# A change to a kernel

A Trainium2 kernel in raw Bass. Each change is traced through the code before it is run; then its result is given, and at the end why.

## The inputs

From the reference program:

~~~python
kernel_name = 'mk_vit_tower_postln_d1_tok_img256_r4_991035'
~~~

The reference program's inputs, by name, type and shape:

~~~text
x: float32 [16, 3, 128, 128]
L0_tok_conv_w: float32 [64, 3, 16, 16]
L0_tok_conv_b: float32 [64]
L0_tok_ln_w: float32 [64]
L0_tok_ln_b: float32 [64]
L0_tok_qkv_w: float32 [192, 64]
L0_tok_qkv_b: float32 [192]
L0_tok_proj_w: float32 [64, 64]
L0_tok_proj_b: float32 [64]
L0_tok_ff_w1: float32 [256, 64]
L0_tok_ff_b1: float32 [256]
L0_tok_ff_w2: float32 [64, 256]
L0_tok_ff_b2: float32 [64]
L0_attn_Wq: float32 [64, 64]
L0_attn_bq: float32 [64]
L0_attn_Wk: float32 [64, 64]
L0_attn_bk: float32 [64]
L0_attn_Wv: float32 [64, 64]
L0_attn_bv: float32 [64]
L0_attn_beta: float32 [2]
L0_ffn_ln1_w: float32 [64]
L0_ffn_ln2_w: float32 [64]
L0_ffn_wq: float32 [64, 64]
L0_ffn_wk: float32 [32, 64]
L0_ffn_wv: float32 [32, 64]
L0_ffn_wo: float32 [64, 64]
L0_ffn_router_w: float32 [8, 64]
L0_ffn_w1: float32 [8, 170, 64]
L0_ffn_w2: float32 [8, 64, 170]
L0_ffn_w3: float32 [8, 170, 64]
~~~

## The kernel

This version passes the check below. Parts that the changes do not touch are left out, as marked.

~~~python
import math
from contextlib import ExitStack
import concourse.bass as bass
from concourse import mybir
ALU = mybir.AluOpType
ACT = mybir.ActivationFunctionType
AX = mybir.AxisListType.X
F32 = mybir.dt.float32
F32R = mybir.dt.float32r
BF16 = mybir.dt.bfloat16
P = 128
B, C, IMG, PATCH = 16, 3, 128, 16
GRID = IMG // PATCH
N = GRID * GRID
D = 64
HALF = 64
COLS = B * N * D // P
HC = COLS // 2
KCH = C * PATCH * PATCH // P
W8 = B // 2
HEADS, HD = 8, 8
SLOTS = HEADS // 2
FF = 256
FH, FHD, FKV = 4, 16, 2
NE, HID = 8, 170
REST = HID - P
PER_REST = P // REST
RESTS = -(-NE // PER_REST)
CH = RESTS + NE
# ... lines 30 to 32 left out
        return range(chunk * PER_REST, min((chunk + 1) * PER_REST, NE))
    return range(chunk - RESTS, chunk - RESTS + 1)
DOWN_AT = [D * n for n in range(CH + 1)]
# ... lines 36 to 41 stand in the diff
PACK_C = dict(aq=P, ak=P, av=P, abq=1, abk=1, abv=D, beta=2, cosines=2 * N,
              fq=P, fq_turned=P, fk=P, fk_turned=P, fv=2 * FKV * FHD, fo=P, router=NE, rope_cos=N, rope_sin=N,
              causal=2 * N, fhead_mask=FH // 2, rank=NE, ln1=1, pick=2 * NE, pick_rest=2 * RESTS * PER_REST)
PACK_D = dict(up=2 * CH * P)
PACK_E = dict(down=DOWN_AT[CH])
def width(pack):
    return sum(pack.values())
def columns(pack, name):
    at = 0
    for key, n in pack.items():
        if key == name:
# ... lines 53 to 59 stand in the diff
        made = {}
        def sem(name):
            if name not in made:
                made[name] = ctx.enter_context(nc.semaphore(name))
            return made[name]
        idle_bf = sb("idle_bf", [P, 512], BF16)
        PS = ctx.enter_context(nc.psum_tensor("PS", [P, 8, 512], F32))
# ... lines 67 to 72 left out
        down_w = sb("down_w", [P, DOWN_AT[CH]])
        def a(name):
            return A[:, columns(PACK_A, name)]
        def b(name):
            return Bp[:, columns(PACK_B, name)]
        def c(name):
            return Cp[:, columns(PACK_C, name)]
# ... lines 80 to 87 stand in the diff
        squares = sb("squares", [P, COLS])
        normed = sb("normed", [P, COLS])
        sq_sums = sb("sq_sums", [P, 8])
        std = sb("std", [P, 8])
        rstd = sb("rstd", [P, 8])
# ... lines 93 to 95 left out
        minus_half = sb("minus_half", [P, 8])
# ... lines 97 to 112 left out
        attended = sb("attended", [P, COLS])
        bias = sb("bias", [P, N])
# ... lines 115 to 126 left out
        h4 = sb("h4", [P, COLS])
# ... lines 128 to 132 left out
        vo3 = sb("vo3", [P, 2, W8, FKV, 2, FHD + 1])
        k3_heads = shared_x[:, 0:W8 * 2 * N].rearrange("q (w h n) -> q w h n", w=W8, h=2)
        causal_bf = sb("causal_bf", [P, 8 * N], BF16)
# ... lines 136 to 146 stand in the diff
        hh = shared_h[:, 0:CH * 2 * COLS].rearrange("q (c s t) -> q c s t", c=CH, s=2)
        small = {k: sb("r_" + k, [P, 8, NE]) for k in
                 ("logits", "shift", "silu_minus", "silu_plus", "over_plus", "minus_exp", "rank1", "below1", "others", "more", "rank2",
                  "below2", "below", "chosen", "weights")}
# ... lines 151 to 153 left out
        route_rows = sb("route_rows", [P, COLS], F32R)
        pick = sb("pick", [P, NE, P], F32R)
        pick_rest = sb("pick_rest", [P, 2 * RESTS, PER_REST * REST], F32R)
        spread_w = up_w[:, 0:4 * COLS].rearrange("q (k c) -> q k c", k=4)
# ... lines 158 to 162 left out
        def const(value):
            n = CONSTS.index(value)
            return consts[:, n:n + 1]
        def tiles(t):
            return t[:, :].rearrange("q (t d) -> q t d", d=D)
        def half(t, g):
            return t[:, g * HC:(g + 1) * HC]
        def vo_part(h2, p, g):
            return vo[HALF * h2:HALF * h2 + HALF, p, 4 * g:4 * g + 4, :, h2, 0:HD]
        def vo3_part(h2, p, g):
            return vo3[HALF * h2:HALF * h2 + HALF, p, 4 * g:4 * g + 4, :, h2, 0:FHD]
        SCORE_BANKS = (6, 2)
# ... lines 175 to 184 stand in the diff
        PARTS_AT = 5
        ROUTE_AT = 6
        ROUTE_TURN = 2 * CH - 2
        CENTRED_BANKS = (6, 7)
        QKV_BANKS = ((0, 1, 4), (6, 7, 5))
        FFN1_BANKS = (6, 1)
# ... lines 191 to 203 stand in the diff
            rows = out.rearrange("(s u p) n d -> s (p n) u d", s=2, p=2)
            for g in range(2):
                sp.wait_ge(sem("out_normed"), g + 1)
                sp.dma_start(rows[0][:, 2 * g:2 * g + 2], tiles(out_sb).rearrange("q (u s) d -> q u s d", s=2)[:, 2 * g:2 * g + 2, 0])\
                    .then_inc(sem("stored"), 16)
            sp.wait_ge(sem("stored"), 64)
        @block.tensor
        def _(pe):
            mm, tp = nc.tensor.matmul, nc.tensor.transpose
            ident = a("ident")
# ... lines 214 to 228 stand in the diff
                for u in (2 * g, 2 * g + 1):
                    t = mm(PS[:, CENTRED_BANKS[g], (u % 2) * P:(u % 2 + 1) * P], emb[:, u * P:(u + 1) * P], a("centring"),
                           start=True, stop=True)
                t.then_inc(sem("emb_centred"), 1)
# ... lines 233 to 253 left out
            def values(src, w, wide, bank, g):
                for u in (2 * g, 2 * g + 1):
                    at = (u % 2) * 2 * wide
                    t = mm(PS[:, bank, at:at + 2 * wide], src[:, u * P:(u + 1) * P], w, start=True, stop=True)
                return t
            def queries_keys_values1(g):
                q_bank, k_bank, v_bank = QKV_BANKS[g]
                pe.wait_ge(sem(f"f1_ready{g}"), 1)
                mm(PS[:, q_bank, 0:HC], b("wq"), half(f1, g), start=True, stop=True).then_inc(sem("q1_mm"), 1)
                mm(PS[:, k_bank, 0:HC], b("wk"), half(f1, g), start=True, stop=True).then_inc(sem("k1_mm"), 1)
                values(f1, b("wv"), D, v_bank, g).then_inc(sem("v1_mm"), 1)
            def scores1(w):
                if w % 4 == 0:
                    pe.wait_ge(sem("q1_act"), w // 4 + 1)
                    pe.wait_ge(sem("k1_act"), w // 4 + 1)
                    pe.wait_ge(sem("k1_dve"), 3 * (w // 4 + 1))
                if w >= 2:
                    pe.wait_ge(sem("att1_shifted"), w - 1)
                if w == 2:
                    pe.wait_ge(sem("q1_act"), 2)
                    pe.wait_ge(sem("kf_ready"), 2)
                for s in range(2):
                    r = slice(HALF * s, HALF * s + HALF)
                    t = mm(PS[:, SCORE_BANKS[w % 2] + s, 0:HC], q_groups[r, w].rearrange("q h n -> q (h n)"),
                           k_slots[r, w].rearrange("q h n -> q (h n)"), start=True, stop=True)
                t.then_inc(sem("att1_scores"), 1)
            def turn1(w):
                pe.wait_ge(sem("att1_shifted"), w + 1)
                if w >= 2:
                    pe.wait_ge(sem("att1_probs"), w - 1)
                for ch in range(4):
                    t = tp(PS[:, w % 2, ch * P:(ch + 1) * P], shifted[:, w % 2, ch * P:(ch + 1) * P], ident)
                t.then_inc(sem("att1_turned"), 1)
            def mix1(w):
                if w % 4 == 0:
                    pe.wait_ge(sem("v1_act"), w // 4 + 1)
                    pe.wait_ge(sem("v1_dve"), w // 4 + 1)
                pe.wait_ge(sem("att1_probs"), w + 1)
                wide = 2 * (HD + 1)
                for s in range(2):
                    r = slice(HALF * s, HALF * s + HALF)
                    for ch in range(4):
                        at = ((w % 4) * 4 + ch) * wide
                        col = (2 * s + ch % 2) * P + (ch // 2) * HALF
                        t = mm(PS[r, 4 + w // 4, at:at + wide], probs[:, w % 2, col:col + HALF],
                               vo[:, w % 2, (w // 2) * 2 + s, ch].rearrange("q e d -> q (e d)"), start=True, stop=True)
                t.then_inc(sem("att1_mixed"), 1)
            def mixed_to_features(name, bank, g):
                pe.wait_ge(sem(name + "_divided"), g + 1)
                for w in range(4 * g, 4 * g + 4):
                    for s in range(2):
                        r = slice(HALF * s, HALF * s + HALF)
                        t = mm(PS[r, bank, (w % 4) * N:(w % 4 + 1) * N], on[r, w, :], ident[r, r], start=True, stop=True)
                t.then_inc(sem(name + "_back"), 1)
            def project1(g):
                pe.wait_ge(sem("att1_ready"), g + 1)
                mm(PS[:, 2 + g, 0:HC], b("proj"), half(attended, g),
# ... lines 311 to 347 stand in the diff
            stay_awake(2, 6)
            turn1(W8 - 1)
            mix1(W8 - 2)
            mixed_to_features("att1", 0, 0)
            mix1(W8 - 1)
# ... lines 353 to 366 left out
            for g in range(2):
                pe.wait_ge(sem("h3_ready"), g + 1)
                cols = slice(g * HC, (g + 1) * HC)
                mm(PS[:, 4 * g, 0:HC], c("aq"), h3[:, cols], start=True, stop=True).then_inc(sem("q2_mm"), 1)
                mm(PS[:, 4 * g + 1, 0:HC], c("ak"), h3[:, cols], start=True, stop=True).then_inc(sem("k2_mm"), 1)
# ... lines 372 to 393 left out
            for g in range(2):
                pe.wait_ge(sem("v2_ready"), g + 1)
                pe.wait_ge(sem("att2_probs"), g + 1)
                for u in (2 * g, 2 * g + 1):
                    for s in range(2):
                        for p in range(2):
                            r = slice(HALF * p, HALF * p + HALF)
                            at = ((u % 2) * 2 + s) * (D + 1)
# ... lines 402 to 418 left out
            def scores3(g, hg):
# ... lines 420 to 422 left out
                for w in range(4 * g, 4 * g + 4):
                    for s in range(2):
                        rows = slice(HALF * s + 32 * hg, HALF * s + 32 * hg + 32)
# ... lines 426 to 436 left out
            def mix3(i):
# ... lines 438 to 442 left out
                for w in range(4 * g, 4 * g + 4):
                    for s in range(2):
                        r = slice(HALF * s, HALF * s + HALF)
                        at = ((w % 4) * FKV + ch) * wide
# ... lines 447 to 503 left out
                pe.wait_ge(sem("xf_ready0"), g + 1)
                pe.wait_ge(sem("xf_ready1"), g + 1)
            pe.wait_ge(sem("up_split"), 3)
# ... lines 507 to 513 stand in the diff
                    router_products()
                if n == ROUTE_TURN:
                    routes_to_rows()
                if n >= UPBUF:
                    pe.wait_ge(sem("hh_ready"), n - UPBUF + 1)
                moving = xf[:, g].rearrange("q s c -> q (s c)")
                for v in range(2):
                    at = (2 * ch + v) * P
                    up = PS[:, UP_BANKS[n % UPBUF][v], :]
                    mm(up, up_hi[:, at:at + P], moving, start=True, stop=False)
                    mm(up, up_lo[:, at:at + P], moving, start=False, stop=True).then_inc(sem("up_mm"), 1)
            def expert_down(e, bank, tok):
                pe.wait_ge(sem("hh_ready"), CH + RESTS + e + 1)
                ch = RESTS + e
                for s in range(2):
                    t = mm(PS[HALF * s:HALF * s + HALF, bank, tok], down_w[:, DOWN_AT[ch]:DOWN_AT[ch] + D], hh[:, ch, s, tok],
                           start=True, stop=True)
                t.then_inc(sem("down_mm"), 1)
            def rests_down(g):
                pe.wait_ge(sem("expert_weighted"), 5 + g)
                tok = slice(g * HC, (g + 1) * HC)
                for ch in range(RESTS):
                    for s in range(2):
                        t = mm(PS[HALF * s:HALF * s + HALF, REST_BANKS[g], tok], down_w[:, DOWN_AT[ch]:DOWN_AT[ch] + D], hh[:, ch, s, tok],
                               start=(ch == 0), stop=(ch == RESTS - 1))
# ... lines 539 to 556 stand in the diff
                           start=False, stop=True, skip_group_check=True)
                return t
            pe.wait_ge(sem("route_rows_made"), 1)
            pe.wait_ge(sem("masks_made"), 3)
# ... lines 561 to 594 stand in the diff
            spread_routes(6)
            spread_routes(7)
            pe.wait_ge(sem("expert_weighted"), 3)
            expert_down(6, DOWN_BANKS[6], every)
            rests_down(0)
            rests_down(1)
            pe.wait_ge(sem("expert_weighted"), 4)
            expert_down(7, DOWN_BANKS[7], every)
# ... lines 603 to 609 stand in the diff
        def _(act):
            f = nc.scalar.activation
            def bring_table(func):
                f(table_use[:, :], const(1.0), func)
# ... lines 614 to 618 left out
            def squares_of(name, ready, count, src):
                for g in range(2):
                    act.wait_ge(sem(ready), count[g])
                    f(half(squares, g), half(src, g), ACT.Square).then_inc(sem(name + "_squared"), 1)
            def gelus(name, u_banks, g):
                act.wait_ge(sem(name + "_up"), g + 1)
                for m in range(2):
                    f(hidden[:, m, :, g * HC:(g + 1) * HC],
# ... lines 627 to 633 stand in the diff
            act.wait_ge(sem("pack_a_loaded"), 16)
# ... lines 635 to 645 stand in the diff
                    t = f(q_groups[:, 4 * g:4 * g + 4, h, :], PS[:, QKV_BANKS[g][0], 0:HC].rearrange("q (w n) -> q w n", n=N), ACT.Identity,
                          scale=b("group_mask")[:, h:h + 1], bias=b("bq")[:, h:h + 1])
                t.then_inc(sem("q1_act"), 1)
            def last_slot1(g):
                act.wait_ge(sem("kf_ready"), g + 1)
                f(k_slots[:, 4 * g:4 * g + 4, SLOTS - 1, :], half(kf, g).rearrange("q (w n) -> q w n", n=N), ACT.Copy,
                  scale=b("slot_mask")[:, SLOTS - 1:SLOTS]).then_inc(sem("k1_act"), 1)
# ... lines 653 to 665 left out
            for w in range(W8):
# ... lines 667 to 669 left out
                f(probs[:, w % 2, :], PS[:, w % 2, :], ACT.Exp, scale=scale1).then_inc(sem("att1_probs"), 1)
# ... lines 671 to 676 left out
            for g in range(2):
                act.wait_ge(sem("att1_back"), g + 1)
                f(half(attended, g), PS[:, g, 0:HC], ACT.Copy).then_inc(sem("att1_ready"), 1)
# ... lines 680 to 692 left out
            for g in range(2):
                at = slice(4 * g, 4 * g + 4)
# ... lines 695 to 725 left out
            def squares3(g):
                act.wait_ge(sem("fo_mm"), g + 1)
                f(half(squares, g), PS[:, 4 * g, 0:HC], ACT.Square, scale=float(D) ** -0.5).then_inc(sem("rms2_squared"), 1)
# ... lines 729 to 732 left out
            def turned_copy(g):
                act.wait_ge(sem("parts_turned"), g + 1)
                f(xf[:, g, 1, :], PS[:, TURNED_BANKS[1][g], 0:HC], ACT.Copy).then_inc(sem("xf_ready1"), 1)
# ... lines 736 to 749 left out
            for n in range(2 * CH):
                act.wait_ge(sem("up_mm"), 2 * n + 1)
                if n >= UPBUF:
                    act.wait_ge(sem("hh_ready"), n - UPBUF + 1)
# ... lines 754 to 758 left out
                if n == ROUTE_AT + 2:
                    act.wait_ge(sem("logits_read"), 1)
                    f(small["silu_plus"][:, :, :], small["shift"][:, :, :], ACT.Silu, scale=-1.0, bias=const(1.0))\
                        .then_inc(sem("router_silu"), 1)
                if n == ROUTE_AT + 3:
                    f(small["silu_minus"][:, :, :], small["shift"][:, :, :], ACT.Silu, bias=const(-1.0))\
                        .then_inc(sem("router_silu"), 1)
# ... lines 766 to 778 stand in the diff
            rows = out.rearrange("(s u p) n d -> s (p n) u d", s=2, p=2)
            for g in range(2):
                act.wait_ge(sem("out_normed"), g + 1)
                act.dma_start(rows[1][:, 2 * g:2 * g + 2], tiles(out_sb).rearrange("q (u s) d -> q u s d", s=2)[:, 2 * g:2 * g + 2, 1])\
                    .then_inc(sem("stored"), 16)
        @block.gpsimd
        def _(pool):
            g_ = nc.gpsimd
            g_.memset(idle_bf[:, :], 0.0).then_inc(sem("idle_made"), 1)
# ... lines 788 to 792 left out
            g_.memset(vo[:, :, :, :, :, :], 0.0).then_inc(sem("vo_set"), 1)
            for h2_ in range(2):
                pool.wait_ge(sem("vo_set"), h2_ + 1)
                g_.memset(vo[HALF * h2_:HALF * h2_ + HALF, :, :, :, h2_, HD:HD + 1], 1.0).then_inc(sem("vo_set"), 1)
            pool.wait_ge(sem("vo_set"), 3)
            g_.memset(vo3[:, :, :, :, :, :], 0.0).then_inc(sem("vo_set"), 1)
            for h2_ in range(2):
# ... lines 800 to 811 stand in the diff
            pool.wait_ge(sem("up_split"), 1)
            g_.tensor_copy(up_hi[:, :], up_w[:, :]).then_inc(sem("up_split"), 1)
            pool.wait_ge(sem("up_split"), 2)
            g_.tensor_tensor(up_lo[:, :], up_w[:, :], up_hi[:, :].bitcast(F32), ALU.subtract).then_inc(sem("up_split"), 1)
            pool.wait_ge(sem("pack_c_loaded"), 16)
            g_.tensor_scalar(router_s[:, :], c("router"), a("ln2"), None, ALU.mult).then_inc(sem("router_made"), 1)
            pool.wait_ge(sem("router_made"), 1)
            g_.tensor_copy(router_parts[:, 0], router_s[:, :]).then_inc(sem("router_made"), 1)
# ... lines 820 to 822 left out
            g_.tensor_copy(causal_bf[:, :].rearrange("q (t n) -> q t n", t=4),
                           c("causal").unsqueeze(1).to_broadcast([P, 4, 2 * N])).then_inc(sem("masks_made"), 1)
            g_.tensor_copy(ident_bf[:, :], a("ident")).then_inc(sem("masks_made"), 1)
            for g in range(2):
                pool.wait_ge(sem("rope_q"), g + 1)
                g_.tensor_tensor(half(q3, g), half(rope[:, 2], g), half(rope[:, 3], g), ALU.add).then_inc(sem("q3_ready"), 1)
            for g in range(2):
                at = slice(4 * g, 4 * g + 4)
                pool.wait_ge(sem("rms2_sq_sum"), g + 1)
                g_.tensor_scalar(std_rms[:, at], sq_sums[:, at], EPS_RMS, None, ALU.add).then_inc(sem("rms2_above"), 1)
                pool.wait_ge(sem("rms2_above"), g + 1)
                g_.tensor_tensor(rstd_rms[:, at], std_rms[:, at], minus_half[:, at], ALU.pow).then_inc(sem("rms2_rstd"), 1)
# ... lines 835 to 866 left out
        def _(ve):
            v = nc.vector
            def block_sums(name, w, n):
                v.reduce_sum(means[:, 0:n], w.rearrange("q (n d) -> q n d", d=D), AX).then_inc(sem(name + "_sum"), 1)
# ... lines 871 to 878 left out
            def sum_squares(name, g):
                ve.wait_ge(sem(name + "_squared"), g + 1)
                v.reduce_sum(sq_sums[:, 4 * g:4 * g + 4], tiles(squares)[:, 4 * g:4 * g + 4], AX)\
                    .then_inc(sem(name + "_sq_sum"), 1)
            def invert(name, g, dst, src):
                ts = slice(4 * g, 4 * g + 4)
                ve.wait_ge(sem(name + "_std"), g + 1)
                v.reciprocal(dst[:, ts], src[:, ts]).then_inc(sem(name + "_rstd"), 1)
            def scale(name, g, dst, src, by):
                ts = slice(4 * g, 4 * g + 4)
# ... lines 889 to 891 left out
            def normalised0(g):
                ts = slice(4 * g, 4 * g + 4)
                ve.wait_ge(sem("ln0_rstd"), g + 1)
                v.tensor_tensor(tiles(normed)[:, ts], PS[:, CENTRED_BANKS[g], 0:HC].rearrange("q (t d) -> q t d", d=D),
                                rstd[:, ts].unsqueeze(2).to_broadcast([P, 4, D]), ALU.mult).then_inc(sem("ln0_normed"), 1)
            def place0(g):
                ve.wait_ge(sem("emb_turned"), g + 1)
                v.scalar_tensor_tensor(out=half(h0, g).rearrange("q (w n) -> q w n", n=N),
                                       in0=PS[:, 4 + g, 0:HC].rearrange("q (w n) -> q w n", n=N), scalar=a("ln_w"),
                                       in1=pos_b[:, :].unsqueeze(1).to_broadcast([P, W8 // 2, N]),
                                       op0=ALU.mult, op1=ALU.add).then_inc(sem("ffn1_in"), 1)
            def centre_values2():
# ... lines 904 to 917 stand in the diff
                    .then_inc(sem("bias_made"), 1)
                ve.wait_ge(sem("bias_made"), 1)
                v.scalar_tensor_tensor(out=bias[:, :], in0=c("cosines")[:, 0:N], scalar=c("beta")[:, 0:1], in1=bias[:, :],
                                       op0=ALU.mult, op1=ALU.add).then_inc(sem("bias_made"), 1)
            def keys1(g):
                ve.wait_ge(sem("k1_mm"), g + 1)
                v.tensor_scalar(half(kf, g), PS[:, QKV_BANKS[g][1], 0:HC], b("bk"), None, ALU.add).then_inc(sem("kf_ready"), 1)
# ... lines 925 to 936 left out
            def shift(name, rows, n):
# ... lines 938 to 941 left out
                v.reduce_max(tops, rows, AX).then_inc(sem(name + "_top"), 1)
# ... lines 943 to 946 left out
            def divide(name, bank, g, heads, size):
# ... lines 948 to 952 left out
                v.tensor_tensor(on[:, 4 * g:4 * g + 4, :].rearrange("q w (h d) -> q w h d", h=heads), mix[:, :, :, 0:size],
                                rec.unsqueeze(3).to_broadcast([P, 4, heads, size]), ALU.mult)\
                    .then_inc(sem(name + "_divided"), 1)
            ve.wait_ge(sem("pack_a_loaded"), 16)
            v.tensor_scalar(pos_b[:, :], a("pos"), a("ln_b"), None, ALU.add).then_inc(sem("pos_b_made"), 1)
            sum_squares("ln0", 0)
# ... lines 959 to 974 stand in the diff
                if w == 0:
                    ve.wait_ge(sem("vo_set"), 3)
                    values1(0)
                    ve.wait_ge(sem("ffn1_down"), 2)
                    v.tensor_scalar(half(f1, 1), PS[:, FFN1_BANKS[1], 0:HC], b("ff2_b"), None, ALU.add).then_inc(sem("f1_ready1"), 1)
# ... lines 980 to 987 left out
                    ve.wait_ge(sem("pack_c_loaded"), 16)
                    centre_values2()
# ... lines 990 to 996 stand in the diff
            for g in range(2):
                ve.wait_ge(sem("proj_mm"), g + 1)
                v.scalar_tensor_tensor(out=half(h2, g), in0=PS[:, 2 + g, 0:HC], scalar=proj_bias[:, 0:1],
                                       in1=half(h0, g), op0=ALU.add, op1=ALU.add).then_inc(sem("ffn2_in"), 1)
            ve.wait_ge(sem("v2_centred"), 2)
            ve.wait_ge(sem("down_w_loaded"), 16)
            centre("down", down_w[:, :], DOWN_AT[CH] // D).then_inc(sem("down_centred"), 1)
            for g in range(2):
                ve.wait_ge(sem("ffn2_down"), g + 1)
                v.scalar_tensor_tensor(out=half(h3, g), in0=PS[:, 6 + g, 0:HC], scalar=b("ff2_b"),
                                       in1=half(h2, g), op0=ALU.add, op1=ALU.add).then_inc(sem("h3_ready"), 1)
            for g in range(2):
                ve.wait_ge(sem("k2_mm"), g + 1)
                v.tensor_scalar(half(k2, g), PS[:, 4 * g + 1, 0:HC], c("abk"), None, ALU.add).then_inc(sem("k2_dve"), 1)
            for g in range(2):
                ts = slice(4 * g, 4 * g + 4)
                rows = PS[:, 4 * g, 0:HC].rearrange("q (w n) -> q w n", n=N)
                ve.wait_ge(sem("att2_scores"), g + 1)
                v.reduce_max(s2_top[:, ts], rows, AX).then_inc(sem("att2_top"), 1)
# ... lines 1016 to 1018 left out
            for g in range(2):
                ve.wait_ge(sem("v2_mm"), g + 1)
                v.tensor_tensor(v2[:, 4 * g:4 * g + 4, 0:D], PS[:, 4 * g + 2, 0:HC].rearrange("q (t d) -> q t d", d=D),
                                c("abv").unsqueeze(1).to_broadcast([P, 4, D]), ALU.add).then_inc(sem("v2_ready"), 1)
# ... lines 1023 to 1026 left out
            for g in range(2):
                ts = slice(4 * g, 4 * g + 4)
                mixed2 = PS[:, 4 * g + 2, 0:4 * (D + 1)].rearrange("q (t d) -> q t d", d=D + 1)
                ve.wait_ge(sem("att2_recip"), g + 1)
                v.tensor_tensor(tiles(o2)[:, ts], mixed2[:, :, 0:D], r2[:, ts].unsqueeze(2).to_broadcast([P, 4, D]),
                                ALU.mult).then_inc(sem("o2_ready"), 1)
# ... lines 1033 to 1038 left out
            for g in range(2):
                invert("rms1", g, rstd_rms, std_rms)
                scale("rms1", g, h4n, sum2, rstd_rms).then_inc(sem("h4n_ready"), 1)
# ... lines 1042 to 1047 left out
            for g in range(2):
                cols = slice(g * HC, (g + 1) * HC)
                for n in range(4):
# ... lines 1051 to 1055 left out
                    if n == 1:
                        t.then_inc(sem("rope_k"), 1)
                        ve.wait_ge(sem("rope_k"), g + 1)
                        v.tensor_tensor(half(kr, g), rope[:, 0, cols], rope[:, 1, cols], ALU.add).then_inc(sem("kr_ready"), 1)
# ... lines 1060 to 1063 left out
            def normalised(g):
                ts = slice(4 * g, 4 * g + 4)
                ve.wait_ge(sem("rms2_rstd"), g + 1)
                v.tensor_tensor(tiles(h5n)[:, ts], PS[:, 4 * g, 0:HC].rearrange("q (t d) -> q t d", d=D),
                                rstd_rms[:, ts].unsqueeze(2).to_broadcast([P, 4, D]), ALU.mult).then_inc(sem("rms2_normed"), 1)
            def low_part(g):
                ts = slice(4 * g, 4 * g + 4)
                ve.wait_ge(sem("high_ready"), g + 1)
                v.tensor_tensor(parts[:, ts, 1, :], tiles(h5n)[:, ts], parts[:, ts, 0, :], ALU.subtract)\
                    .then_inc(sem("parts_ready"), 1)
# ... lines 1074 to 1079 stand in the diff
            divide("att3", 3, 0, FH, FHD)
            shift3(3)
            sum_squares("rms2", 0)
            normalised(0)
            divide("att3", 7, 1, FH, FHD)
# ... lines 1085 to 1090 stand in the diff
            logit_parts = PS[:, LOGITS_BANK, 0:16 * NE].rearrange("q (t l e) -> q t e l", l=2, e=NE)
            routes = route_parts[:, :, 2, :]
            routed = sem("router_step")
            helped = sem("router_help")
            def top_of(dst, src):
                return v.reduce_max(few[dst][:, :], small[src][:, :, :], AX)
            def sum_of(dst, src):
                return v.reduce_sum(few[dst][:, :], small[src][:, :, :], AX)
            for n in range(2 * CH):
                g, ch = n // CH, n % CH
                ve.wait_ge(sem("gated"), n + 1)
                ve.wait_ge(sem("up_mm"), 2 * n + 2)
                v.tensor_tensor(hh[:, ch, :, g * HC:(g + 1) * HC], PS[:, UP_BANKS[n % UPBUF][1], :].rearrange("q (s c) -> q s c", s=2),
                                gate[:, n % UPBUF, :].rearrange("q (s c) -> q s c", s=2), ALU.mult).then_inc(sem("hh_ready"), 1)
                if n == HIGH_AFTER - 1:
# ... lines 1106 to 1111 stand in the diff
                    ve.wait_ge(sem("logits_mm"), 1)
                    v.reduce_sum(small["logits"][:, :, :], logit_parts, AX).then_inc(sem("logits_made"), 1)
                if n == ROUTE_AT + 1:
                    ve.wait_ge(sem("logits_made"), 1)
                    top_of("top", "logits").then_inc(routed, 1)
                if n == ROUTE_AT + 2:
                    ve.wait_ge(sem("logits_read"), 1)
                    v.scalar_tensor_tensor(out=small["rank1"][:, :, :], in0=small["shift"][:, :, :], scalar=0.0, in1=rank,
                                           op0=ALU.is_equal, op1=ALU.mult).then_inc(routed, 1)
# ... lines 1121 to 1126 left out
                if n == ROUTE_AT + 5:
                    ve.wait_ge(helped, 2)
                    v.scalar_tensor_tensor(out=small["others"][:, :, :], in0=small["below1"][:, :, :], scalar=0.0,
                                           in1=small["minus_exp"][:, :, :], op0=ALU.is_lt, op1=ALU.mult).then_inc(routed, 1)
                if n == ROUTE_AT + 6:
                    ve.wait_ge(routed, 5)
                    v.tensor_reduce(few["second"][:, :], small["others"][:, :, :], AX, ALU.min).then_inc(routed, 1)
                if n == ROUTE_AT + 7:
                    ve.wait_ge(helped, 3)
                    v.scalar_tensor_tensor(out=small["rank2"][:, :, :], in0=small["more"][:, :, :], scalar=0.0, in1=rank,
                                           op0=ALU.is_equal, op1=ALU.mult).then_inc(routed, 1)
# ... lines 1138 to 1141 left out
                if n == ROUTE_AT + 9:
                    ve.wait_ge(helped, 5)
                    v.scalar_tensor_tensor(out=small["chosen"][:, :, :], in0=small["below"][:, :, :], scalar=0.0,
                                           in1=small["minus_exp"][:, :, :], op0=ALU.is_equal, op1=ALU.mult).then_inc(routed, 1)
                    ve.wait_ge(routed, 10)
                    sum_of("total", "chosen").then_inc(routed, 1)
                if n == ROUTE_AT + 10:
                    ve.wait_ge(routed, 11)
                    v.scalar_tensor_tensor(out=few["total_eps"][:, :], in0=few["sum"][:, :], scalar=1e-9, in1=few["total"][:, :],
# ... lines 1151 to 1156 stand in the diff
                v.tensor_tensor(hh[0:used, t // 2, t % 2, :], PS[0:used, REST_SPREAD_BANKS[t], :], hh[0:used, t // 2, t % 2, :], ALU.mult)\
                    .then_inc(sem("rest_weighted"), 1)
            for t in range(4):
                weight_rest(t)
            for e in range(NE - 1):
                ve.wait_ge(sem("down_mm"), e + 1)
                ve.wait_ge(sem("routes_out"), e + 1)
# ... lines 1164 to 1180 left out
            ve.wait_ge(sem("routes_out"), NE)
# ... lines 1182 to 1186 left out
            for g in range(2):
                invert("lnf", g, rstd, std)
                ts = slice(4 * g, 4 * g + 4)
                ve.wait_ge(sem("lnf_rstd"), g + 1)
                v.tensor_tensor(tiles(out_sb)[:, ts], PS[:, FINAL_BANKS[g], 0:HC].rearrange("q (t d) -> q t d", d=D),
                                rstd[:, ts].unsqueeze(2).to_broadcast([P, 4, D]), ALU.mult).then_inc(sem("out_normed"), 1)
def layouts(np, t):
# ... lines 1194 to 1196 left out
        return np.concatenate([m, m], axis=0)
# ... lines 1198 to 1210 left out
        return np.ascontiguousarray(np.concatenate([parts[k] for k in names], axis=1))
# ... lines 1212 to 1215 left out
    conv = w("L0_tok_conv_w").reshape(D, KCH, P).transpose(1, 2, 0)
    pixels = w("x").reshape(2, W8, C, GRID, 2, PATCH // 2, GRID, PATCH).transpose(2, 4, 5, 7, 0, 1, 3, 6).reshape(KCH, P, 2 * COLS)
    pack_a = pack(PACK_A, dict(
        ident=np.eye(P, dtype=np.float32), conv_b=col(w("L0_tok_conv_b")),
# ... lines 1220 to 1224 left out
    pack_b = pack(PACK_B, dict(
# ... lines 1226 to 1245 left out
    pack_c = pack(PACK_C, dict(
# ... lines 1247 to 1256 left out
        pick=((spread_row % NE == np.arange(2 * NE)[None, :] // 2) & (spread_row // NE % 2 == np.arange(2 * NE)[None, :] % 2)).astype(np.float32),
# ... lines 1258 to 1260 left out
    down = np.zeros((P, DOWN_AT[CH]), np.float32)
    w2 = w("L0_ffn_w2").transpose(0, 2, 1)
    for ch in range(CH):
        for n, ex in enumerate(experts_of(ch)):
            rows, part = (slice(n * REST, (n + 1) * REST), slice(P, HID)) if ch < RESTS else (slice(0, P), slice(0, P))
            for v, name in enumerate(("L0_ffn_w1", "L0_ffn_w3")):
# ... lines 1267 to 1274 stand in the diff
    from concourse.bass_utils import run_bass_kernel_spmd
    nc = bacc.Bacc("TRN2", target_bir_lowering=False, num_devices=1)
    arrays, args = {}, []
# ... lines 1278 to 1284 left out
~~~

## The check

Each version is built for the chip and then run in the instruction-level simulator with its race detector on. The run must end, and the outputs must be finite and agree with the reference within bounds. A version can fail by a data race, a semaphore race, a deadlock, NaN or inf, wrong values, a read of memory that it has not written, or a refusal by the build. The simulator fills memory that was never written with NaN and refuses most reads of bytes that still belong to an earlier tile.

## Change 1, to the kernel above

~~~diff
--- before.py
+++ after.py
@@ -36,6 +36,7 @@
 EPS = 1e-5
 EPS_RMS = 1e-6
 XW = 2 * COLS + D
+PAIR = 4 * HC
 PACK_A = dict(ident=P, conv_b=1, centring=P, pos=N, ln_w=1, ln_b=1, ln2=1)
 PACK_B = dict(ff1=FF, ff1_b=2, ff2=2 * D, ff2_b=1, wq=P, wk=P, wv=P, proj=P, bq=2, bk=1, bv=1, bp=1,
               slot_mask=SLOTS, group_mask=2)
@@ -53,7 +54,7 @@
             return slice(at, at + n)
         at += n
     raise KeyError(name)
-def build(nc, x, conv, pack_a, pack_b, pack_c, pack_d, pack_e, out):
+def build(nc, x0, x1, pack_a, pack_b, pack_c, pack_d, pack_e, out):
     with ExitStack() as ctx:
         def sb(name, shape, dt=F32):
             return ctx.enter_context(nc.sbuf_tensor(name, shape, dt))
@@ -80,8 +81,8 @@
         shared_x = sb("shared_x", [P, KCH * XW])
         shared_f = sb("shared_f", [P, 4 * COLS])
         shared_h = sb("shared_h", [P, CH * 2 * COLS])
-        x_sb = shared_x[:, 0:2 * KCH * 2 * HC].rearrange("q (g k c) -> q g k c", g=2, k=KCH)
-        conv_sb = shared_x[:, 2 * KCH * 2 * HC:KCH * XW].rearrange("q (k d) -> q k d", k=KCH)
+        x0_sb = shared_x[:, 0:KCH // 2 * (PAIR + 2 * D)].rearrange("q (n c) -> q n c", n=KCH // 2)
+        x1_sb = shared_x[:, KCH // 2 * (PAIR + 2 * D):KCH * XW].rearrange("q (n c) -> q n c", n=KCH // 2)
         kf = sb("kf", [P, COLS])
         emb = kf
         means = sb("means", [P, DOWN_AT[CH] // D])
@@ -136,11 +137,10 @@
         ident_bf = sb("ident_bf", [P, P], BF16)
         attended3 = attended
         h5 = f1
+        h45 = attended
         h5n = normed
         parts = sb("parts", [P, W8, 2, N])
         xf = sb("xf", [P, 2, 2, HC], F32R)
-        fo_centred = sb("fo_centred", [P, P])
-        twice = sb("twice", [P, P])
         router_s = sb("router_s", [P, NE])
         router_parts = sb("router_parts", [P, 2, NE], F32R)
         gate = shared_f[:, 0:UPBUF * COLS].rearrange("q (k c) -> q k c", k=UPBUF)
@@ -175,10 +175,10 @@
         TURNED_BANKS = ((1, 4), (3, 7))
         UP_BANKS = ((2, 6), (1, 3), (0, 5))
         DOWN_BANKS = (4, 7, 1, 3, 4, 7, 1, 3)
-        REST_SPREAD_BANKS = (1, 3, 0, 5, 0, 5)
+        REST_SPREAD_BANKS = (1, 3, 2, 6, 2, 6)
         LOGITS_BANK = 4
         ROUTED_BANK = 7
-        SPREAD_BANKS = (2, 6)
+        SPREAD_BANKS = (0, 5, 0, 5, 2, 6, 2, 6)
         FINAL_BANKS = (0, 5)
         REST_BANKS = (4, 7)
         HIGH_AFTER = 1
@@ -191,13 +191,12 @@
         block = ctx.enter_context(nc.Block())
         @block.sync
         def _(sp):
-            sp.dma_start(conv_sb, conv.rearrange("q (k d) -> q k d", k=KCH)).then_inc(sem("x_loaded0_0"), 16)
-            for k in range(KCH):
-                sp.dma_start(x_sb[:, 0, k, :], x[0, k]).then_inc(sem(f"x_loaded0_{k}"), 16)
+            for n in range(KCH // 2):
+                sp.dma_start(x0_sb[:, n, :], x0[n]).then_inc(sem(f"x_loaded0_{n}"), 16)
             sp.dma_start(A[:, :], pack_a).then_inc(sem("pack_a_loaded"), 16)
             sp.dma_start(Bp[:, :], pack_b).then_inc(sem("pack_b_loaded"), 16)
             for n in range(KCH // 2):
-                sp.dma_start(x_sb[:, 1, 2 * n:2 * n + 2, :], x[1, 2 * n:2 * n + 2].rearrange("k q c -> q k c")).then_inc(sem(f"x_loaded1_{n}"), 16)
+                sp.dma_start(x1_sb[:, n, :], x1[n]).then_inc(sem(f"x_loaded1_{n}"), 16)
             sp.dma_start(up_w[:, :], pack_d).then_inc(sem("up_w_loaded"), 16)
             sp.dma_start(Cp[:, :], pack_c).then_inc(sem("pack_c_loaded"), 16)
             sp.dma_start(down_w[:, :], pack_e).then_inc(sem("down_w_loaded"), 16)
@@ -214,15 +213,15 @@
             def stay_awake(n, bank, cols=512):
                 for _ in range(n):
                     mm(PS[:, bank, 0:cols], idle_bf[:, 0:P], idle_bf[:, 0:cols], start=True, stop=True)
-            def conv_products(g, k):
-                if g:
-                    pe.wait_ge(sem(f"x_loaded1_{k // 2}"), 16)
-                else:
-                    pe.wait_ge(sem(f"x_loaded0_{k}"), 16 if k else 32)
-                for s in range(2):
-                    m = mm(PS[HALF * s:HALF * s + HALF, 4 + g, 0:HC], conv_sb[:, k, :], x_sb[:, g, k, s * HC:(s + 1) * HC],
-                           start=(k == 0), stop=(k == KCH - 1))
-                if k == KCH - 1:
+            def conv_products(g, n):
+                pe.wait_ge(sem(f"x_loaded{g}_{n}"), 16)
+                piece = x1_sb if g else x0_sb
+                for k in range(2):
+                    for s in range(2):
+                        m = mm(PS[HALF * s:HALF * s + HALF, 4 + g, 0:HC], x0_sb[:, n, PAIR + k * D:PAIR + (k + 1) * D],
+                               piece[:, n, (2 * k + s) * HC:(2 * k + s + 1) * HC],
+                               start=(n == 0 and k == 0), stop=(n == KCH // 2 - 1 and k == 1))
+                if n == KCH // 2 - 1:
                     m.then_inc(sem(f"conv_summed{g}"), 1)
             def centre_embedding(g):
                 pe.wait_ge(sem(f"emb_ready{g}"), 1)
@@ -311,37 +310,46 @@
                    start=True, stop=True).then_inc(sem("proj_mm"), 1)
             pe.wait_ge(sem("idle_made"), 1)
             stay_awake(7, 3)
-            for k in range(KCH):
-                conv_products(0, k)
+            conv_products(0, 0)
             stay_awake(1, 3)
+            conv_products(0, 1)
+            stay_awake(1, 3)
+            conv_products(0, 2)
+            stay_awake(2, 3, 256)
             pe.wait_ge(sem("pack_a_loaded"), 16)
             centre_embedding(0)
+            stay_awake(1, 3)
+            conv_products(1, 0)
             pe.wait_ge(sem("pack_b_loaded"), 16)
             mm(PS[:, 2, 0:1], b("proj"), b("bv"), start=True, stop=True).then_inc(sem("proj_bv"), 1)
-            for k in range(3):
-                stay_awake(1, 3)
-                conv_products(1, k)
             stay_awake(1, 3)
+            conv_products(1, 1)
             turn_embedding(0)
-            conv_products(1, 3)
             stay_awake(1, 3)
+            conv_products(1, 2)
             ffn_up("ffn1", h0, (0, 2), 0)
-            conv_products(1, 4)
-            conv_products(1, 5)
+            stay_awake(1, 3)
+            centre_embedding(1)
             ffn_down("ffn1", 0, FFN1_BANKS[0])
-            centre_embedding(1)
+            stay_awake(2, 3, 256)
             queries_keys_values1(0)
-            stay_awake(2, 3)
+            stay_awake(1, 3)
             turn_embedding(1)
+            stay_awake(1, 3)
             pe.wait_ge(sem("proj_bias_made"), 1)
             ffn_up("ffn1", h0, (0, 2), 1)
             pe.wait_ge(sem("vo_set"), 3)
             scores1(0)
-            turn1(0)
+            stay_awake(1, 1)
             ffn_down("ffn1", 1, FFN1_BANKS[1])
             scores1(1)
+            turn1(0)
             queries_keys_values1(1)
-            for w in range(2, W8):
+            stay_awake(1, 3, 256)
+            turn1(1)
+            mix1(0)
+            scores1(2)
+            for w in range(3, W8):
                 scores1(w)
                 turn1(w - 1)
                 mix1(w - 2)
@@ -507,7 +515,10 @@
             half_ready(0)
             for n in range(2 * CH):
                 g, ch = n // CH, n % CH
+                if n == 2:
+                    pe.wait_ge(sem("h45_ready"), 1)
                 if n == PARTS_AT:
+                    pe.wait_ge(sem("h45_ready"), 2)
                     parts_to_features(1)
                 if n == ROUTE_AT:
                     half_ready(1)
@@ -539,18 +550,15 @@
                 t.then_inc(sem("rest_mm"), 1)
             def spread_routes(e):
                 rows = slice(4 * NE * (e % 4), 4 * NE * (e % 4 + 1))
-                mm(PS[:, SPREAD_BANKS[e % 2], :], pick[rows, e, :], route_rows[rows, :], start=True, stop=True)\
+                mm(PS[:, SPREAD_BANKS[e], :], pick[rows, e, :], route_rows[rows, :], start=True, stop=True)\
                     .then_inc(sem("routes_spread"), 1)
             def spread_rests(t, group):
                 rows = slice(4 * NE * group, 4 * NE * (group + 1))
                 mm(PS[0:PER_REST * REST, REST_SPREAD_BANKS[t], :], pick_rest[rows, t, :], route_rows[rows, :], start=True, stop=True)\
                     .then_inc(sem("rests_spread"), 1)
             def open_final(g):
-                pe.wait_ge(sem("rest_weighted"), 5 + g)
-                mm(PS[:, FINAL_BANKS[g], 0:HC], twice[:, :], half(h4, g), start=True, stop=True, skip_group_check=True)
-                for u in (2 * g, 2 * g + 1):
-                    mm(PS[:, FINAL_BANKS[g], (u % 2) * P:(u % 2 + 1) * P], attended3[:, u * P:(u + 1) * P], fo_centred[:, :],
-                       start=False, stop=True, skip_group_check=True)
+                pe.wait_ge(sem("h45_centred"), g + 1)
+                mm(PS[:, FINAL_BANKS[g], 0:HC], ident, half(h45, g), start=True, stop=True, skip_group_check=True)
             def turn_into_final(src, g):
                 for u in (2 * g, 2 * g + 1):
                     t = mm(PS[:, FINAL_BANKS[g], (u % 2) * P:(u % 2 + 1) * P], src[:, u * P:(u + 1) * P], ident,
@@ -561,34 +569,33 @@
             pe.wait_ge(sem("hh_ready"), 2 * CH - 2)
             spread_rests(0, 0)
             spread_rests(1, 1)
+            pe.wait_ge(sem("hh_ready"), 2 * CH - 1)
+            spread_routes(0)
+            spread_routes(1)
             pe.wait_ge(sem("down_centred"), 1)
             every = slice(0, COLS)
             expert_down(0, DOWN_BANKS[0], every)
-            pe.wait_ge(sem("hh_ready"), 2 * CH - 1)
+            pe.wait_ge(sem("hh_ready"), 2 * CH)
             spread_rests(2, 2)
             spread_rests(3, 3)
             expert_down(1, DOWN_BANKS[1], every)
-            pe.wait_ge(sem("hh_ready"), 2 * CH)
-            spread_routes(0)
-            spread_routes(1)
             pe.wait_ge(sem("rest_weighted"), 1)
             expert_down(2, DOWN_BANKS[2], every)
-            pe.wait_ge(sem("rest_weighted"), 2)
-            expert_down(3, DOWN_BANKS[3], every)
             pe.wait_ge(sem("routes_out"), 2)
             spread_routes(2)
             spread_routes(3)
             pe.wait_ge(sem("rest_weighted"), 4)
             spread_rests(4, 0)
             spread_rests(5, 1)
+            expert_down(3, DOWN_BANKS[3], every)
             pe.wait_ge(sem("expert_weighted"), 1)
             expert_down(4, DOWN_BANKS[4], every)
-            pe.wait_ge(sem("routes_out"), 4)
+            pe.wait_ge(sem("rest_weighted"), 6)
             spread_routes(4)
             spread_routes(5)
             pe.wait_ge(sem("expert_weighted"), 2)
             expert_down(5, DOWN_BANKS[5], every)
-            pe.wait_ge(sem("fo_centred"), 1)
+            pe.wait_ge(sem("routes_out"), 4)
             open_final(0)
             open_final(1)
             pe.wait_ge(sem("routes_out"), 6)
@@ -603,7 +610,6 @@
             for g in range(2):
                 pe.wait_ge(sem("total6_ready"), g + 1)
                 turn_into_final(total6, g)
-            for g in range(2):
                 pe.wait_ge(sem("last_weighted"), g + 1)
                 turn_into_final(product[:, NE - 1], g).then_inc(sem("h6_ready"), 1)
         @block.scalar
@@ -627,7 +633,7 @@
                       PS[:, u_banks[g]:u_banks[g] + 2, m * HC:(m + 1) * HC],
                       ACT.Gelu_apprx_tanh, bias=b("ff1_b")[:, m:m + 1]).then_inc(sem(name + "_gelu"), 1)
             act.wait_ge(sem("consts_made"), 1)
-            bring_table(ACT.Gelu_apprx_tanh)
+            bring_table(ACT.Sqrt)
             def squares0(g):
                 act.wait_ge(sem("emb_centred"), g + 1)
                 f(half(squares, g), PS[:, CENTRED_BANKS[g], 0:HC], ACT.Square).then_inc(sem("ln0_squared"), 1)
@@ -635,11 +641,14 @@
             act.wait_ge(sem("conv_summed0"), 1)
             f(half(emb, 0), PS[:, 4, 0:HC], ACT.Identity, bias=a("conv_b")).then_inc(sem("emb_ready0"), 1)
             squares0(0)
+            act.wait_ge(sem("ln0_sq_sum"), 1)
+            f(std[:, 0:4], sq_sums[:, 0:4], ACT.Sqrt, scale=1.0 / D, bias=const(EPS)).then_inc(sem("ln0_std"), 1)
+            bring_table(ACT.Gelu_apprx_tanh)
             act.wait_ge(sem("pack_b_loaded"), 16)
             gelus("ffn1", (0, 2), 0)
+            squares0(1)
             act.wait_ge(sem("ffn1_down"), 1)
             f(half(f1, 0), PS[:, FFN1_BANKS[0], 0:HC], ACT.Identity, bias=b("ff2_b")).then_inc(sem("f1_ready0"), 1)
-            squares0(1)
             def queries1(g):
                 act.wait_ge(sem("q1_mm"), g + 1)
                 for h in range(2):
@@ -766,13 +775,14 @@
                 if n == ROUTE_TURN - 1:
                     act.wait_ge(sem("routes_turned"), 1)
                     f(route_rows[:, :], PS[:, ROUTED_BANK, :], ACT.Copy).then_inc(sem("route_rows_made"), 1)
-            bring_table(ACT.Sqrt)
             for e in range(NE):
                 act.wait_ge(sem("routes_spread"), e + 1)
                 if e >= 4:
                     act.wait_ge(sem("expert_weighted"), e - 3)
-                f(spread_w[:, e % 4, :], PS[:, SPREAD_BANKS[e % 2], :], ACT.Copy).then_inc(sem("routes_out"), 1)
-            for g in range(2):
+                f(spread_w[:, e % 4, :], PS[:, SPREAD_BANKS[e], :], ACT.Copy).then_inc(sem("routes_out"), 1)
+            for g in range(2):
+                if g == 0:
+                    bring_table(ACT.Sqrt)
                 act.wait_ge(sem("h6_ready"), g + 1)
                 f(half(squares, g), PS[:, FINAL_BANKS[g], 0:HC], ACT.Square).then_inc(sem("lnf_squared"), 1)
             roots("lnf", std, 1.0 / D, EPS)
@@ -800,12 +810,10 @@
                 pool.wait_ge(sem("vo_set"), h2_ + 4)
                 g_.memset(vo3[HALF * h2_:HALF * h2_ + HALF, :, :, :, h2_, FHD:FHD + 1], 1.0).then_inc(sem("vo_set"), 1)
             pool.wait_ge(sem("vo_set"), 6)
-            for g in range(2):
-                at = slice(4 * g, 4 * g + 4)
-                pool.wait_ge(sem("ln0_sq_sum"), g + 1)
-                g_.tensor_scalar(std[:, at], sq_sums[:, at], 1.0 / D, EPS, ALU.mult, ALU.add).then_inc(sem("ln0_above"), 1)
-                pool.wait_ge(sem("ln0_above"), g + 1)
-                g_.tensor_tensor(rstd[:, at], std[:, at], minus_half[:, at], ALU.pow).then_inc(sem("ln0_rstd"), 1)
+            pool.wait_ge(sem("ln0_sq_sum"), 2)
+            g_.tensor_scalar(std[:, 4:8], sq_sums[:, 4:8], 1.0 / D, EPS, ALU.mult, ALU.add).then_inc(sem("ln0_above"), 1)
+            pool.wait_ge(sem("ln0_above"), 1)
+            g_.tensor_tensor(rstd[:, 4:8], std[:, 4:8], minus_half[:, 4:8], ALU.pow).then_inc(sem("ln0_rstd"), 1)
             pool.wait_ge(sem("pack_a_loaded"), 16)
             pool.wait_ge(sem("up_w_loaded"), 16)
             g_.tensor_scalar(up_w[:, :], up_w[:, :], a("ln2"), None, ALU.mult).then_inc(sem("up_split"), 1)
@@ -904,14 +912,6 @@
                 centre("av", c("av"), 2).then_inc(sem("v2_centred"), 1)
                 ve.wait_ge(sem("v2_centred"), 1)
                 centre("abv", c("abv"), 1).then_inc(sem("v2_centred"), 1)
-            def centre_output3():
-                v.tensor_scalar(twice[:, :], a("ident"), 2.0, None, ALU.mult)
-                block_sums("fo", c("fo"), 2)
-                ve.wait_ge(sem("fo_sum"), 1)
-                v.scalar_tensor_tensor(out=fo_centred[:, :].rearrange("q (n d) -> q n d", d=D),
-                                       in0=means[:, 0:2].unsqueeze(2).to_broadcast([P, 2, D]), scalar=-1.0 / D,
-                                       in1=c("fo").rearrange("q (n d) -> q n d", d=D), op0=ALU.mult, op1=ALU.add)\
-                    .then_inc(sem("fo_centred"), 1)
             def make_bias():
                 v.tensor_scalar(q2_bias[:, :], c("abq"), float(D) ** -0.5, None, ALU.mult)
                 v.tensor_scalar(bias[:, :], c("cosines")[:, N:2 * N], c("beta")[:, 1:2], None, ALU.mult)\
@@ -959,16 +959,17 @@
             ve.wait_ge(sem("pack_b_loaded"), 16)
             ve.wait_ge(sem("proj_bv"), 1)
             v.tensor_tensor(proj_bias[:, :], PS[:, 2, 0:1], b("bp"), ALU.add).then_inc(sem("proj_bias_made"), 1)
+            invert("ln0", 0, rstd, std)
             normalised0(0)
             ve.wait_ge(sem("pos_b_made"), 1)
             place0(0)
             ve.wait_ge(sem("conv_summed1"), 1)
             v.tensor_scalar(half(emb, 1), PS[:, 5, 0:HC], a("conv_b"), None, ALU.add).then_inc(sem("emb_ready1"), 1)
+            sum_squares("ln0", 1)
+            normalised0(1)
             keys1(0)
-            sum_squares("ln0", 1)
+            place0(1)
             first_slots1(0, range(3))
-            normalised0(1)
-            place0(1)
             for w in range(W8):
                 bank = SCORE_BANKS[w % 2]
                 shift("att1", PS[:, bank:bank + 2, 0:HC].rearrange("q b (h n) -> q b h n", n=N), w)
@@ -990,7 +991,6 @@
                 if w == 5:
                     make_bias()
                 if w == 6:
-                    centre_output3()
                     divide("att1", 4, 0, HEADS, HD)
             divide("att1", 5, 1, HEADS, HD)
             ve.wait_ge(sem("proj_bias_made"), 1)
@@ -1074,6 +1074,8 @@
             def turned_copy(g):
                 ve.wait_ge(sem("parts_turned"), g + 1)
                 v.tensor_copy(xf[:, g, 0, :], PS[:, TURNED_BANKS[0][g], 0:HC]).then_inc(sem("xf_ready0"), 1)
+            def residual(g):
+                v.tensor_tensor(half(h45, g), PS[:, 4 * g, 0:HC], half(h4, g), ALU.add).then_inc(sem("h45_ready"), 1)
             shift3(0)
             shift3(1)
             shift3(2)
@@ -1085,6 +1087,7 @@
             low_part(0)
             turned_copy(0)
             sum_squares("rms2", 1)
+            residual(0)
             def spread(name):
                 return few[name][:, :].unsqueeze(2).to_broadcast([P, 8, NE])
             rank = c("rank").unsqueeze(1).to_broadcast([P, 8, NE])
@@ -1106,6 +1109,7 @@
                     normalised(1)
                 if n == HIGH_AFTER:
                     low_part(1)
+                    residual(1)
                 if n == PARTS_AT - 2:
                     turned_copy(1)
                 if n == ROUTE_AT:
@@ -1151,6 +1155,16 @@
                                            op0=ALU.mult, op1=ALU.add).then_inc(routed, 1)
                     ve.wait_ge(routed, 12)
                     v.reciprocal(few["rtotal"][:, :], few["total_eps"][:, :]).then_inc(routed, 1)
+                if n in (ROUTE_AT + 11, ROUTE_AT + 12):
+                    g = n - ROUTE_AT - 11
+                    ts = slice(4 * g, 4 * g + 4)
+                    v.reduce_sum(means[:, ts], tiles(h45)[:, ts], AX).then_inc(sem("h45_sum"), 1)
+                if n in (ROUTE_AT + 13, ROUTE_AT + 14):
+                    g = n - ROUTE_AT - 13
+                    ts = slice(4 * g, 4 * g + 4)
+                    ve.wait_ge(sem("h45_sum"), g + 1)
+                    v.scalar_tensor_tensor(out=tiles(h45)[:, ts], in0=means[:, ts].unsqueeze(2).to_broadcast([P, 4, D]),
+                                           scalar=-1.0 / D, in1=tiles(h45)[:, ts], op0=ALU.mult, op1=ALU.add).then_inc(sem("h45_centred"), 1)
             def weight_rest(t):
                 used = REST * len(experts_of(t // 2))
                 ve.wait_ge(sem("rests_spread"), t + 1)
@@ -1267,8 +1281,9 @@
                 up[ch, v, rows] = w(name)[ex, part]
             down[rows, DOWN_AT[ch]:DOWN_AT[ch] + D] = w2[ex, part]
     pack_d = np.ascontiguousarray(both(up.reshape(2 * CH * P, D).T))
-    x = np.ascontiguousarray(pixels.reshape(KCH, P, 2, 2, HC).transpose(3, 0, 1, 2, 4).reshape(2, KCH, P, 2 * HC))
-    return dict(x=x, conv=np.ascontiguousarray(conv.transpose(1, 0, 2).reshape(P, KCH * D)), pack_a=pack_a, pack_b=pack_b, pack_c=pack_c, pack_d=pack_d, pack_e=down)
+    x = pixels.reshape(KCH // 2, 2, P, 2, 2, HC).transpose(4, 0, 2, 1, 3, 5).reshape(2, KCH // 2, P, PAIR)
+    weights = conv.reshape(KCH // 2, 2, P, D).transpose(0, 2, 1, 3).reshape(KCH // 2, P, 2 * D)
+    return dict(x0=np.ascontiguousarray(np.concatenate([x[0], weights], axis=2)), x1=np.ascontiguousarray(x[1]), pack_a=pack_a, pack_b=pack_b, pack_c=pack_c, pack_d=pack_d, pack_e=down)
 def kernel(**inputs):
     import numpy as np
     import concourse.bacc as bacc
~~~

### Trace

1. The diff, in its order.
 - `PAIR = 4 * HC`. `build` takes `x0, x1` in place of `x, conv`. `x0_sb`/`x1_sb` re-cut `shared_x`.
 - `h45 = attended`; `fo_centred` and `twice` are removed.
 - `REST_SPREAD_BANKS` and `SPREAD_BANKS` change (banks 0, 5, 2, 6).
 - SP loads three `x0` pieces and three `x1` pieces.
 - `conv_products(g, n)` handles a pair of chunks, banks 4 and 5.
 - The PE opening is reordered, with more `stay_awake` on banks 1 and 3.
 - PE waits on `h45_ready` at n == 2 and PARTS_AT.
 - `spread_routes`, `open_final` and the tail order change (banks 0, 5, 2, 6; `h45_centred`).
 - ACT: Sqrt table first, `ln0_std` for group 0, `squares0(1)` earlier, later table load.
 - Pool: the ln0 root only for group 1.
 - DVE: `invert("ln0", 0)`, reordered ln0 group 1, no `centre_output3`, new `residual`, h45 sums and centring.
 - Host layout of x0 and x1.

2. Sizes. COLS = 16*64*64/128 = 512, HC = 256, KCH = 6, XW = 1088, PAIR = 1024. `x0_sb` takes 3*(1024+128) = 3456 columns, and `x1_sb` runs from 3456 to 6*1088 = 6528, that is 3*1024. The host's x[0] piece plus 2*D weights has 1152 columns. The slice `(2*k+s)*HC` ends at 1024, and the weights start at PAIR. The layouts agree.

3. Conv semaphores. `x_loaded{g}_{n}` now gets one DMA of 16 and one threshold of 16. Group 1 reads its weights from `x0_sb[:, n]`; PE waited for that piece in `conv_products(0, n)`. This closes.

4. Does group 0's ln0 semaphore admit a wrong increment? DVE `sum_squares("ln0", 0)` raises `ln0_sq_sum` to 1, ACT writes std[0:4] and raises `ln0_std`, and `invert` raises `ln0_rstd` to 1, which `normalised0(0)` awaits. Pool's increment needs `ln0_sq_sum` at 2, which DVE issues only after that wait. Pool touches columns 4:8 only. No mixing is possible. `const(EPS)` depends on CONSTS, which is left out.

5. Can the opening deadlock? PE issues `centre_embedding(1)` before `ffn_down("ffn1", 0)`. ACT runs gelus(0), then `squares0(1)` (emb_centred 2), then f1_ready0 (ffn1_down 1). DVE's emb_ready1 follows place0(0), which needs the earlier `turn_embedding(0)`. DVE's `keys1(0)` needs k1_mm 1, issued before `turn_embedding(1)`, and `place0(1)` follows that. The chain is acyclic.

6. Banks up to `scores1(0)`. `ffn_down` group 0 writes bank 6 after normalised0(0) has read it, ordered through ln0_normed and ffn1_in. QKV group 0 uses 0, 1, 4; banks 0 and 1 were read by gelus(0), bank 4 by place0(0). `scores1(0)` writes banks 6 and 7; ACT's f1 read and DVE's normalised0(1) are behind f1_ready0 and ln0_normed 2.

7. Is the new `stay_awake(1, 1)` safe? Bank 1 holds k of group 0, read by `keys1(0)`. `scores1(0)` waits `k1_act` >= 1, and `last_slot1(0)` waits `kf_ready` >= 1 before that, so the read is complete. `ffn_down("ffn1", 1, 1)` then writes bank 1 in PE order. Closed.

8. Next, `scores1(1)`: SCORE_BANKS[1] = 2, so `PS[:, SCORE_BANKS[w % 2] + s, 0:HC]` writes bank 2 for s = 0 and bank 3 for s = 1, columns 0:256, and `att1_scores` goes to 2. Then come `turn1(0)`, which waits `att1_shifted` >= 1, and `queries_keys_values1(1)`, which waits `f1_ready1` >= 1. Then comes the new `stay_awake(1, 3, 256)`: `mm(PS[:, bank, 0:cols], ...)`, start=True, bank 3, columns 0:256. These are the very bytes of `scores1(1)`, s = 1. Has DVE read them by then?

9. DVE's loop at w = 0: `shift("att1", PS[:, 6:8, 0:HC])`, then in `if w == 0:` it runs `values1(0)`, waits `ffn1_down` 2 and increments `f1_ready1`. The w = 1 trip is the first that reaches `shift` on `PS[:, bank:bank + 2, 0:HC]` with bank = 2, that is banks 2 and 3. So `f1_ready1` at 1 is given before shift(1), and `att1_shifted` >= 1 is given by shift(0). Neither wait of PE covers shift(1). The first wait that does is `turn1(1)`, `att1_shifted` >= 2, and it stands after `stay_awake`.

10. The other direction: shift(1) can wait at most for the `att1_scores` increment of `scores1(1)`. `stay_awake` comes after that increment, so that wait does not hold DVE until it is over. Could the left-out body of `shift` move the order? Its printed `v.reduce_max(tops, rows, AX)` reads rows in the w = 1 trip, after DVE's own `f1_ready1` increment, so no hidden wait there can put the read before PE's write. A hidden wait would have to follow a later PE increment: `turn1(1)` needs `att1_shifted` 2, produced by shift(1) itself, and a k1_mm or v1_mm wait would name the QKV matmuls before `stay_awake`. PE's write of zeros and DVE's read of bank 3 are therefore unordered. The PSUM page of the Trainium skill states that a TensorE write and a VectorE read in one bank and quadrant at once collide, without arbitration. If the write lands first, half the scores of w = 1 become zeros.

11. Remaining places, briefly. `h45_ready` 1 precedes n = 2, whose UP_BANKS are (0, 5), so residual(0) has read bank 0; `h45_ready` 2 precedes `parts_to_features(1)`, so bank 4 is read too. CH = 11, so the last n is 21, and ROUTE_AT+14 = 20 is reached. n = 20 uses banks 0 and 5, and `hh_ready` 21 precedes `spread_routes(0)`; n = 21 uses 2 and 6, and `hh_ready` 22 precedes `spread_rests(2, 2)`. `spread_routes(4)` waits rest_weighted 6 and `open_final` waits routes_out 4, so those banks have been read.

12. Weighing. Loads, ln0 and the tail banks hold on the printed lines. The fault is `stay_awake(1, 3, 256)` on the live scores of w = 1, ordered neither way against `shift` w = 1 on any schedule. The race detector should meet it early in attention 1, before any output values are compared. The forecast is a data race on PSUM bank 3.

Verdict before the run: it fails with a data race (chance of passing: 4 in 100).

### Result

The version failed with a data race.

~~~text
PsumBankConflict: PSUM bank conflict (core 0): PE WRITE(PS) and the earlier DVE READ(PS) both use PSUM bank 3, partitions 0-31, and nothing orders them: the earlier instruction is DVE instruction #20 and engine PE is only synchronized with DVE instructions through #19.
Prior Instruction I-1183 : DVE TensorReduce wait:S[att1_scores]>=2 out=[dt.float32@top_set+8:[[16, 128], [1, 8]]] in=[dt.float32@PS_set+1024:[[4096, 128], [512, 2], [64, 4], [1, 64]]] op=AluOpType.max axis=AxisListType.X  update:S[att1_top]++1
Current Instruction I-182 :  PE Matmult out=[dt.float32@PS_set+1536:[[4096, 128], [1, 256]]] in=[dt.bfloat16@idle_bf_set:[[512, 128], [1, 256]], dt.bfloat16@idle_bf_set:[[512, 128], [1, 128]]] start_tensor_calc=True stop_tensor_calc=True tile_size=(128, 128) tile_position=(0, 0) 
~~~

## Trying a fix

Steps 8 to 10 found this fault. The PE WRITE is the 256-column `stay_awake(1, 3, 256)` on bank 3. DVE instruction #20 is the `reduce_max` of `shift` at w = 1, waiting for `att1_scores` >= 2, while PE is synchronized only through #19.

~~~diff
--- before.py
+++ after.py
@@ -346,5 +346,5 @@
             turn1(0)
             queries_keys_values1(1)
-            stay_awake(1, 3, 256)
+            stay_awake(1, 1, 256)
             turn1(1)
             mix1(0)
~~~

Bank 1 is free there: DVE's read of the ffn1 result of group 1 raises `f1_ready1`, for which `queries_keys_values1(1)` waits, and `keys1(0)` read earlier. The next writer, `turn1(1)`, follows on PE and overwrites the filler. Bank 3 keeps its scores until `turn1(1)` has waited for `att1_shifted` >= 2. No semaphore count or space changes. What remains is a second fault hidden later, in the reordered attention or the new tail, which the trace found sound on the printed lines. Chance of passing: 80 in 100.

The patched version passed the check.

The run confirms that the filler in bank 1 meets no conflict and that no second fault stopped the check; the patched version was not run on a chip. The patch cures the fault: it moves the write to bytes already read, adds no wait, and keeps the filler, its width and its place. It gives up nothing of the change.

## Why change 1 failed

A filler matmul is a real write to its bank. It may run only after a wait on PE that covers the last read of what the bank holds. The waits passed before it, `att1_shifted` >= 1 and `f1_ready1` >= 1, are both given by DVE before `shift` at w = 1, so they do not cover that read.

Before the change no filler stood between `scores1(1)` and that read, and the next printed write to bank 3, `scores1(3)`, waits for `att1_shifted` >= 2.

The fault would be real on a chip too (not run): the PSUM page of the Trainium skill says that a TensorE write and a VectorE read of one bank and quadrant at once raise `PSUM_COLLISION`, and that the colliding reader mostly gets wrong data. Without overlap in time, a filler that lands first still leaves zeros as scores. The collision rule comes from that page, the missing order from the code.

The trace in hindsight. The forecast before the first run was right, by the true cause. Step 9 decided it by showing that neither wait of PE covers `shift` at w = 1, and step 8 named the bytes that the message prints.

The 3456 and 6528 columns, CH = 11, the last n = 21, ROUTE_AT + 14 = 20 and the bank pairs at n = 2, 20 and 21 hold when recounted.

Step 4 left `const(EPS)` to lines left out. Step 6 leans on `ln0_normed` 2, whose wait is not printed, though `k1_dve` >= 3 probably covers it too. Step 10 reasoned round the unprinted part of `shift` and needed only the printed reduce. The pass of the patched version fits steps 3 to 7 and 11 in the simulator.

To carry over. When a filler matmul is added to keep TensorE busy, treat it as a write to its bank: find the last reader of that bank and check that a wait already passed on PE covers that very read, here `att1_shifted` >= 2 and not >= 1.
